# A change to a kernel

A Trainium2 kernel in raw Bass. Each change is traced through the code before it is run; then its result is given, and at the end why.

## The inputs

The reference program's inputs, by name, type and shape:

~~~text
r_dense_t: float32 [512, 256]
ids: int32 [512, 26]
tbl_0: float32 [1000, 64]
tbl_1: float32 [125000, 64]
tbl_2: float32 [1000, 64]
tbl_3: float32 [12500, 64]
tbl_4: float32 [12500, 64]
tbl_5: float32 [12500, 64]
tbl_6: float32 [1000, 64]
tbl_7: float32 [12500, 64]
tbl_8: float32 [1000, 64]
tbl_9: float32 [1250, 64]
tbl_10: float32 [125000, 64]
tbl_11: float32 [1250, 64]
tbl_12: float32 [1250, 64]
tbl_13: float32 [1000, 64]
tbl_14: float32 [1000, 64]
tbl_15: float32 [1250, 64]
tbl_16: float32 [1000, 64]
tbl_17: float32 [1250, 64]
tbl_18: float32 [125000, 64]
tbl_19: float32 [1000, 64]
tbl_20: float32 [1250, 64]
tbl_21: float32 [1000, 64]
tbl_22: float32 [12500, 64]
tbl_23: float32 [1000, 64]
tbl_24: float32 [1000, 64]
tbl_25: float32 [1000, 64]
W_top1: float32 [768, 512]
b_top1: float32 [512]
W_top2: float32 [512, 256]
b_top2: float32 [256]
W_top3: float32 [256, 1]
L0_rec_Wd: float32 [128, 256]
L0_rec_gd: float32 [128]
L0_rec_bd: float32 [128]
L0_rec_Ws: float32 [128, 64]
L0_rec_gs: float32 [128]
L0_rec_bs: float32 [128]
L0_rec_Wsi: float32 [32, 26]
L0_rec_gsi: float32 [32]
L0_rec_bsi: float32 [32]
L0_rec_Wl: float32 [512, 528]
L0_rec_gl: float32 [512]
L0_rec_bl: float32 [512]
~~~

## The kernel

This version passes the check below. Parts that the changes do not touch are left out, as marked.

~~~python
from contextlib import ExitStack
import numpy as np
import concourse.bass as bass
from concourse import mybir
ALU = mybir.AluOpType
ACT = mybir.ActivationFunctionType
AX = mybir.AxisListType
F32 = mybir.dt.float32
I32 = mybir.dt.int32
P = 128
VOCAB = [1000, 125000, 1000, 12500, 12500, 12500, 1000, 12500, 1000, 1250, 125000, 1250, 1250, 1000,
         1000, 1250, 1000, 1250, 125000, 1000, 1250, 1000, 12500, 1000, 1000, 1000]
NF = len(VOCAB)
D = 64
EW = 128
PR = 32
B = 512
CHUNKS = B // P
HALF = P // 2
TILES = HALF * NF // P
QUARTERS = 4
QB = HALF // QUARTERS
SLOTS = CHUNKS * QUARTERS
SPAN = 6
MAXD = 512
USED = 384
DENSE = 256
H1 = 512
H2 = 256
BANDS = 4
BAND = PR // BANDS
MOMENTS = PR + 2
KU = USED // P
KD = DENSE // P
EPS = 1e-5
def pair_pieces():
    pieces, at = [], 0
# ... lines 38 to 45 left out
PIECES = pair_pieces()
KZ = PIECES[-1][0] + 1
MOVES = 16 * (len(PIECES) + 1)
LAST_BY_SP = [piece for piece in PIECES if piece[0] % 2 == 0]
LAST_BY_ACT = [piece for piece in PIECES if piece[0] % 2 == 1]
def first_sample(t):
    return P * t // NF
def tiles_of(q):
    end = [-(-(q1 + 1) * QB * NF // P) for q1 in range(QUARTERS)]
    begin = end[q - 1] if q else 0
    return begin, end[q] - begin
def mix_parts(q):
    parts = []
    for t in range(TILES):
        lo = max(q * QB, first_sample(t))
        hi = min((q + 1) * QB, (P * (t + 1) - 1) // NF + 1)
        if lo < hi:
            parts.append((t, lo - first_sample(t), lo - q * QB, hi - lo))
    return parts
PACK = {}
# ... lines 66 to 69 left out
PACKED = max(end for _, end in PACK.values())
PAIR_PACK = {}
# ... lines 72 to 75 left out
PAIR_COLUMNS = max(end for _, end in PAIR_PACK.values())
def tower(nc, table, ids, offs, small, row_w, owner, dense_t, wd_t, pairs, wl, w1, w2, z_dram, s_dram, out):
    with ExitStack() as ctx:
        def sb(name, shape, dt=F32):
            return ctx.enter_context(nc.sbuf_tensor(name, shape, dt))
        def psum(name, shape):
            return ctx.enter_context(nc.psum_tensor(name, shape, F32))
        def sem(name):
            return ctx.enter_context(nc.semaphore(name))
        turn_ps = psum("turn_ps", [P, 512])
        quad_ps = psum("quad_ps", [P, 512])
        mix_ps = psum("mix_ps", [P, 512])
        dots_ps = psum("dots_ps", [P, 512])
        proj_ps = psum("proj_ps", [P, 2, 512])
        o_ps = psum("o_ps", [P, 512])
        o_turn_ps = psum("o_turn_ps", [P, 512])
        dense_ps = [o_ps[:], o_turn_ps[:], o_ps[:], o_turn_ps[:]]
        x_ps = dots_ps
        xsum_ps = dots_ps
        moment_ps = o_ps[0:MOMENTS, :]
        h1_ps = [quad_ps[:], mix_ps[:], turn_ps[:], proj_ps[:, 0, :]]
        h2_ps = [dots_ps[:], proj_ps[:, 1, :]]
        h2_last_ps = o_turn_ps
        y_ps = o_ps[:, 0:CHUNKS]
        ids_sb = sb("ids_sb", [P, CHUNKS * TILES * 2], I32)
        offs_sb = sb("offs_sb", [P, CHUNKS * TILES * 2], I32)
        rows_sb = sb("rows_sb", [P, CHUNKS * TILES * 2], I32)
        e_rows = sb("e_rows", [P, CHUNKS, TILES, 2 * D])
        e_unit = sb("e_unit", [P, TILES, 2 * D])
        e_cols = sb("e_cols", [P, 2, 4 * P])
        e_prod = sb("e_prod", [P, 4 * 2, D])
        var_n = sb("var_n", [P, 8])
        std_n = sb("std_n", [P, 8])
# ... lines 109 to 122 left out
        eye_sb, ws_sb, wsi_sb, gs_sb, gd_sb, bd_sb, gl_sb, bl_sb, b1_sb, b2_sb, w3_sb = (
            small_sb[:, begin:end] for begin, end in PACK.values())
# ... lines 125 to 159 left out
        w1_sb = sb("w1_sb", [P, KU + KD, H1])
        w2_sb = sb("w2_sb", [P, H1 // P, H2])
        o_sq = sb("o_sq", [P, MAXD])
        o_var = sb("o_var", [P, 1])
        o_std = sb("o_std", [P, 1])
        o_rstd = sb("o_rstd", [P, 1])
        o_unit = sb("o_unit", [P, USED])
        o_sb = sb("o_sb", [P, KU, B])
        h1_dense = sb("h1_dense", [P, H1 // P, B])
        h1_sb = sb("h1_sb", [P, H1 // P, B])
        h2_sb = sb("h2_sb", [P, H2 // P, B])
        y_out = sb("y_out", [P, CHUNKS])
        ids_in, small_in, mixw_in, dense_in = sem("ids_in"), sem("small_in"), sem("mixw_in"), sem("dense_in")
        w1_in, wl_in, w2_in, out_done = sem("w1_in"), sem("wl_in"), sem("w2_in"), sem("out_done")
        pairs_in, w1_dense_in = sem("pairs_in"), sem("w1_dense_in")
        gathered = [[sem(f"gathered{chunk}_{q}") for q in range(QUARTERS)] for chunk in range(CHUNKS)]
        rows_ready = sem("rows_ready")
        consts = sem("consts")
        prep_dve, prep_pe, prep_act = sem("prep_dve"), sem("prep_pe"), sem("prep_act")
        turned, cols_ready, quad_done, var_ready, std_ready, unit_ready = (
            sem(n) for n in ("turned", "cols_ready", "quad_done", "var_ready", "std_ready", "unit_ready"))
        mixed, f_ready, projected, sq_ready, ssq_ready, stdp_ready = (
            sem(n) for n in ("mixed", "f_ready", "projected", "sq_ready", "ssq_ready", "stdp_ready"))
        y_ready, x_placed, dotted, z_saved, z_moved = (
# ... lines 184 to 188 left out
        xsum_done, xsum_saved, pick_ready, moment_done, moment_saved, moment_ready = (
            sem(n) for n in ("xsum_done", "xsum_saved", "pick_ready", "moment_done", "moment_saved", "moment_ready"))
        o_done, osq_done, ostd_done, orstd_done, o_scaled, o_turned, o_saved, x_ready, moments_ready = (
            sem(n) for n in ("o_done", "osq_done", "ostd_done", "orstd_done", "o_scaled", "o_turned",
                             "o_saved", "x_ready", "moments_ready"))
        wl_summed, z_out = sem("wl_summed"), sem("z_out")
        dense_done, dense_saved, wl_mean_ready, wl_ready, h1_summed, o_saved_dve = (
            sem(n) for n in ("dense_done", "dense_saved", "wl_mean_ready", "wl_ready", "h1_summed", "o_saved_dve"))
        h1_done, h1_ready, h2_done, h2_ready, top_done, y_done = (
            sem(n) for n in ("h1_done", "h1_ready", "h2_done", "h2_ready", "top_done", "y_done"))
        block = ctx.enter_context(nc.Block())
        def place(s):
            return s // QUARTERS, s % QUARTERS
        def wait(eng, semaphore, count):
            if not isinstance(count, int) or count > 0:
                eng.wait_ge(semaphore, count)
        def is_last(chunk):
            return isinstance(chunk, int) and chunk == CHUNKS - 1
        def o_turned_to(chunk, j):
            if is_last(chunk) and j == KU - 1:
                return h1_ps[H1 // P - 1][:, 0:P]
            return o_turn_ps[:, P * j:P * (j + 1)]
        def read_piece(eng, chunk, pairs_on_rows, piece, semaphore):
            t, row, band, pair, number = piece
            eng.dma_start(pairs_on_rows[row:row + number, t, :, :],
                          z_dram[chunk, band, :, :].rearrange("(k p) (c g) -> (p c) k g", k=4, g=PR)[pair:pair + number, :, :]
                          ).then_inc(semaphore, 16)
        def read_moments(eng, chunk, semaphore):
            eng.dma_start(moments[0:PR, chunk, :, :], s_dram[chunk, :, :].rearrange("(k p) g -> p k g", k=4)
                          ).then_inc(semaphore, 16)
        @block.sync
        def _(sp):
            sp.dma_start(ids_sb[:], ids).then_inc(ids_in, 16)
            sp.dma_start(offs_sb[:], offs).then_inc(ids_in, 16)
            sp.dma_start(small_sb[:], small).then_inc(small_in, 16)
            sp.dma_start(wd_sb[:], wd_t).then_inc(dense_in, 16)
            sp.dma_start(dense_sb[:], dense_t).then_inc(dense_in, 16)
            sp.dma_start(w1_sb[:, KU:KU + KD, :], w1[:, KU:KU + KD, :]).then_inc(w1_dense_in, 16)
            sp.dma_start(row_w_sb[:], row_w).then_inc(mixw_in, 16)
            sp.dma_start(owner_sb[:], owner).then_inc(mixw_in, 16)
            sp.dma_start(pairs_sb[:], pairs).then_inc(pairs_in, 16)
            for q in range(3):
                sp.wait_ge(gathered[0][q], 32 * tiles_of(q)[1])
                begin, end = q * KZ // 3, (q + 1) * KZ // 3
                sp.dma_start(wl_sb[:, begin:end, :], wl[:, begin:end, :]).then_inc(wl_in, 16)
            sp.wait_ge(gathered[0][3], 32 * tiles_of(3)[1])
            sp.dma_start(w1_sb[:, 0:KU, :], w1[:, 0:KU, :]).then_inc(w1_in, 16)
            sp.dma_start(w2_sb[:], w2).then_inc(w2_in, 16)
            def write_z(chunk):
                sp.wait_ge(z_saved, chunk * QUARTERS + QUARTERS)
                mine = z_mine[:, bass.ds(chunk, 1), :, :]
                sp.dma_start(z_dram[bass.ds(chunk, 1), :, :, :].rearrange("s b p n -> p (s b) n"),
                             mine[:, :, 1:PR + 1, :].rearrange("p s (b c) g -> p (s b) (c g)", b=BANDS)).then_inc(z_out, 16)
                sp.dma_start(s_dram[bass.ds(chunk, 1), :, :].rearrange("s p g -> p (s g)"),
                             mine[:, :, 0, :].rearrange("p s g -> p (s g)")).then_inc(z_out, 16)
                sp.wait_ge(z_out, chunk * 32 + 32)
            def read_z(chunk):
                for piece in PIECES:
                    read_piece(sp, chunk, z_pairs, piece, z_moved)
                read_moments(sp, chunk, z_moved)
            write_z(0)
            read_z(0)
            for chunk in range(1, CHUNKS - 1):
                write_z(chunk)
                sp.wait_ge(o_done, chunk)
                sp.wait_ge(moments_ready, chunk)
                read_z(chunk)
            last = CHUNKS - 1
            sp.wait_ge(z_saved, SLOTS)
            sp.dma_start(z_dram[last, :, :, :].rearrange("b p n -> p b n"),
                         z_mine[:, last, 1:PR + 1, :].rearrange("p (b c) g -> p b (c g)", b=BANDS)).then_inc(z_last_out, 16)
            sp.wait_ge(z_last_out, 16)
            for piece in LAST_BY_SP:
                read_piece(sp, last, z_last, piece, z_last_in[piece[0]])
            sp.wait_ge(s_last_out, 16)
            read_moments(sp, last, s_last_in)
            sp.wait_ge(y_done, 1)
            sp.dma_start(out, y_out[:]).then_inc(out_done, 16)
            sp.wait_ge(out_done, 16)
        @block.gpsimd
        def _(pool):
            pool.memset(ones[:], 1.0).then_inc(consts, 1)
            pool.memset(eps[:], EPS).then_inc(consts, 1)
            pool.memset(gram[:], 0.0).then_inc(consts, 1)
            pool.memset(proj_w[:], 0.0).then_inc(consts, 1)
            pool.memset(feats[:, :, :, 0], 1.0).then_inc(consts, 1)
            pool.wait_ge(rows_ready, 1)
            def after_round(i):
                if i >= 1:
                    pool.wait_ge(dotted, i)
                elif i == 0:
                    pool.wait_ge(mixed, 1)
            for chunk in range(CHUNKS):
                for q in range(QUARTERS):
                    after_round(chunk * QUARTERS + q - 2)
                    t0, nt = tiles_of(q)
                    for t in range(t0, t0 + nt):
                        for ab in range(2):
                            col = (chunk * TILES + t) * 2 + ab
                            pool.indirect_dma_start(
                                out=e_rows[:, chunk, t, D * ab:D * (ab + 1)], out_offset=None, in_=table,
                                in_offset=bass.IndirectOffsetOnAxis(ap=rows_sb[:, col:col + 1], axis=0),
                            ).then_inc(gathered[chunk][q], 16)
        @block.tensor
        def _(pe):
# ... lines 294 to 296 left out
            pe.matmul(quad_ps[:, 0:PR], ones[0:NF, :], wsi_c[:], start=True, stop=True).then_inc(prep_pe, 1)
            pe.transpose(turn_ps[:, 0:D], ws_c[:], eye_sb[0:D, 0:D]).then_inc(prep_pe, 1)
            pe.wait_ge(prep_act, 2)
            pe.matmul(mix_ps[:, 0:D], ws_rows[:].rearrange("p a d -> p (a d)"), ws_rows[:, 0, :], start=True,
                      stop=True).then_inc(prep_pe, 1)
            pe.wait_ge(prep_act, 3)
            pe.transpose(o_turn_ps[0:D, 0:EW], ws_grows[:], eye_sb).then_inc(prep_pe, 1)
            pe.wait_ge(dense_in, 32)
            pe.wait_ge(prep_dve, 3)
            for j in range(KD):
                mm = pe.matmul(x_ps[:], wd_c[:, j, :], dense_sb[:, j, :], start=(j == 0), stop=(j == KD - 1))
            mm.then_inc(prep_pe, 1)
            def top_dense(j):
                if j >= 2:
                    pe.wait_ge(dense_saved, j - 1)
                for c in range(KD):
                    mm = pe.matmul(dense_ps[j], w1_sb[:, KU + c, P * j:P * (j + 1)], dense_sb[:, c, :],
                                   start=(c == 0), stop=(c == KD - 1))
                mm.then_inc(dense_done, 1)
            pe.wait_ge(w1_dense_in, 16)
            top_dense(0)
            pe.wait_ge(prep_act, 6)
            pe.matmul(proj_ps[:, 1, :], ones[:], x_sq[:], start=True, stop=True).then_inc(prep_pe, 1)
            def sum_x():
                pe.wait_ge(x_ready, 1)
                pe.matmul(xsum_ps[:], ones[:], x_sb[:], start=True, stop=True).then_inc(xsum_done, 1)
            def weigh_moments(first, number):
                pe.wait_ge(wl_in, 16 * 3)
                pe.wait_ge(pick_ready, 1)
                pe.wait_ge(dense_saved, H1 // P)
                for c in range(first, first + number):
                    mm = pe.matmul(moment_ps, pick[:, c, :], wl_sb[:, c, :], start=(c == 0), stop=(c == KZ - 1))
                if first + number == KZ:
                    mm.then_inc(moment_done, 1)
            def turn(s):
                chunk, q = place(s)
                t0, nt = tiles_of(q)
                pe.wait_ge(gathered[chunk][q], 32 * nt)
                wait(pe, cols_ready, s)
                for t in range(nt):
                    mm = pe.transpose(turn_ps[:, P * t:P * (t + 1)], e_rows[:, chunk, t0 + t, :], eye_sb)
                mm.then_inc(turned, 1)
            def mix(s):
                _, q = place(s)
                pe.wait_ge(unit_ready, s + 1)
                wait(pe, f_ready, 2 * s)
                for n, (t, lo, at, number) in enumerate(mix_parts(q)):
                    mm = pe.matmul(mix_ps[:, PR * at:PR * (at + number)], e_unit[:, t, :],
                                   mixw_sb[:, t, lo:lo + number, :].rearrange("k b p -> k (b p)"),
                                   start=(n == 0), stop=(n == len(mix_parts(q)) - 1), skip_group_check=True)
                mm.then_inc(mixed, 1)
            def quad(s):
                _, q = place(s)
                _, nt = tiles_of(q)
                pe.wait_ge(cols_ready, s + 1)
                wait(pe, var_ready, s)
                for t in range(nt):
                    mm = pe.matmul(quad_ps[:, P * t:P * (t + 1)], e_cols[:, q % 2, P * t:P * (t + 1)], gram[:],
                                   start=True, stop=True)
                mm.then_inc(quad_done, 1)
            def dots(s):
                _, q = place(s)
                if s == 0:
                    pe.wait_ge(xsum_saved, 1)
                pe.wait_ge(y_ready, 2 * s + 2)
                pe.wait_ge(x_placed, s + 1)
                wait(pe, z_saved, s)
                for g in range(2 * QB // 4):
                    for k in range(4):
                        f = feats[:, q % 2, 4 * g + k, :]
                        mm = pe.matmul(dots_ps[PR * k:PR * (k + 1), (PR + 1) * g:(PR + 1) * (g + 1)], f[:, 2:PR + 2],
                                       f[:, 0:PR + 1], start=True, stop=True)
                mm.then_inc(dotted, 1)
            def project(s, ab):
                _, q = place(s)
                wait(pe, y_ready, 2 * s - 1 + ab)
                pe.wait_ge(f_ready, 2 * s + ab + 1)
                pe.matmul(proj_ps[:, ab, :], proj_w[:], f_sb[:, q % 2, ab, :], start=True,
                          stop=True).then_inc(projected, 1)
            def linear(chunk, part=range(KZ + 1)):
                pe.wait_ge(wl_ready, KZ)
                pe.wait_ge(moment_ready, 1)
                wait(pe, o_scaled, chunk)
                if not is_last(chunk):
                    pe.wait_ge(z_moved, chunk * MOVES + MOVES)
                pairs_on_rows, moments_on_rows = (z_last, moment_last) if is_last(chunk) else (z_pairs, moment_cols)
                for c in part:
                    if is_last(chunk) and c < KZ:
                        pe.wait_ge(z_last_in[c], 16 * sum(piece[0] == c for piece in PIECES))
                    if c < KZ:
                        pe.matmul(o_ps[:], pairs_on_rows[:, c, :, :].rearrange("p k g -> p (k g)"), wl_sb[:, c, :],
                                  start=(c == 0), stop=False)
                    else:
                        pe.wait_ge(moments_ready, chunk + 1)
                        pe.matmul(o_ps[:], moments_on_rows[:], moment_w[:], start=False, stop=True).then_inc(o_done, 1)
            def turn_o(chunk):
                pe.wait_ge(o_scaled, chunk + 1)
                wait(pe, o_saved, chunk)
                if is_last(chunk):
                    pe.wait_ge(h1_summed, H1 // P)
                for j in range(KU):
                    mm = pe.transpose(o_turned_to(chunk, j), o_unit[:, P * j:P * (j + 1)], eye_sb)
                mm.then_inc(o_turned, 1)
            def top_1(j, first, number):
                for c in range(KU):
                    mm = pe.matmul(h1_ps[j][:, P * first:P * (first + number)], w1_sb[:, c, P * j:P * (j + 1)],
                                   o_sb[:, c, P * first:P * (first + number)], start=(c == 0), stop=(c == KU - 1))
                return mm
            for i in range(SLOTS - 1):
                turn(i)
                if i >= 1:
                    project(i - 1, 0)
                quad(i)
                if i >= 1:
                    project(i - 1, 1)
                mix(i)
                if i == 1:
                    sum_x()
                if i < 3:
                    top_dense(i + 1)
                if i == 3:
                    weigh_moments(0, 3)
                if i == 4:
                    weigh_moments(3, KZ - 3)
                if i in (6, 10):
                    linear(i // 4 - 1, range(0, 3))
                if i in (7, 11):
                    linear(i // 4 - 1, range(3, KZ + 1))
                if i in (9, 13):
                    turn_o(i // 4 - 2)
                if i == SLOTS - 2:
                    linear(CHUNKS - 2, range(0, 4))
                    project(i, 0)
                    project(i, 1)
                if i >= 1:
                    dots(i - 1)
            last = SLOTS - 1
            turn(last)
            quad(last)
            linear(CHUNKS - 2, range(4, KZ + 1))
            mix(last)
            dots(last - 1)
            project(last, 0)
            project(last, 1)
            pe.wait_ge(w1_in, 16)
            pe.wait_ge(o_saved, CHUNKS - 2)
            pe.wait_ge(var_ready, SLOTS)
            pe.wait_ge(cols_ready, SLOTS)
            top_1(0, 0, CHUNKS - 2)
            turn_o(CHUNKS - 2)
            top_1(1, 0, CHUNKS - 2)
            top_1(2, 0, CHUNKS - 2)
            dots(last)
            pe.wait_ge(o_saved, CHUNKS - 1)
            for j in range(3):
                top_1(j, CHUNKS - 2, 1).then_inc(h1_done, 1)
            top_1(3, 0, CHUNKS - 1).then_inc(h1_done, 1)
            def top_2(first, number, turn, part=range(H1 // P)):
                for c in part:
                    pe.wait_ge(h1_ready, H1 // P * turn + c + 1)
                    for j in range(H2 // P):
                        to = (h2_last_ps[:, P * j:P * (j + 1)] if turn else h2_ps[j][:, P * first:P * (first + number)])
                        mm = pe.matmul(to, w2_sb[:, c, P * j:P * (j + 1)],
                                       h1_sb[:, c, P * first:P * (first + number)],
                                       start=(c == 0 and not (turn and j)),
                                       stop=(c == H1 // P - 1), skip_group_check=True)
                        if c == H1 // P - 1:
                            mm.then_inc(h2_done, 1)
            def top_3(first, number, turn):
                pe.wait_ge(h2_ready, H2 // P * (turn + 1))
                for chunk in range(first, first + number):
                    for c in range(H2 // P):
                        mm = pe.matmul(y_ps[:, chunk:chunk + 1], h2_sb[:, c, P * chunk:P * (chunk + 1)], w3_sb[:, c:c + 1],
                                       start=(c == 0), stop=(c == H2 // P - 1))
                return mm
            pe.wait_ge(w2_in, 16)
            pe.wait_ge(z_saved, SLOTS)
            top_2(0, CHUNKS - 1, 0, range(0, 2))
            linear(CHUNKS - 1)
            top_2(0, CHUNKS - 1, 0, range(2, 3))
            turn_o(CHUNKS - 1)
            top_2(0, CHUNKS - 1, 0, range(3, 4))
            pe.wait_ge(o_saved, CHUNKS)
            pe.wait_ge(o_saved_dve, 1)
            for j in range(H1 // P):
                top_1(j, CHUNKS - 1, 1).then_inc(h1_done, 1)
            top_2(CHUNKS - 1, 1, 1)
            top_3(0, CHUNKS - 1, 0)
            top_3(CHUNKS - 1, 1, 1).then_inc(top_done, 1)
        @block.scalar
        def _(act):
            act.wait_ge(consts, 5)
            act.activation(x_std[:, 0:1], eps[:, 0:1], ACT.Sqrt)
            act.wait_ge(small_in, 16)
            act.wait_ge(prep_pe, 1)
            for half in range(2):
                for ab in range(2):
                    last = act.copy(f_sb[D:P, half, ab, :].rearrange("p (b q) -> p b q", q=PR),
                                    quad_ps[D:P, 0:PR].unsqueeze(1).to_broadcast([P - D, QB, PR]))
            last.then_inc(prep_act, 1)
            act.wait_ge(prep_pe, 2)
            act.copy(ws_rows[:], turn_ps[:, 0:D].unsqueeze(1).to_broadcast([P, 2, D])).then_inc(prep_act, 1)
            act.activation(ws_grows[:], turn_ps[:, 0:D], ACT.Copy, scale=gs_sb[:, 0:1]).then_inc(prep_act, 1)
            act.wait_ge(prep_pe, 3)
            act.copy(gram[0:D, 0:D], mix_ps[0:D, 0:D])
            act.copy(gram[D:P, D:P], mix_ps[D:P, 0:D]).then_inc(prep_act, 1)
            act.wait_ge(prep_pe, 4)
            act.copy(proj_w[D:D + 1, :], ws_sb[D:D + 1, :])
            act.copy(proj_w[0:D, :], o_turn_ps[0:D, 0:EW]).then_inc(prep_act, 1)
            act.wait_ge(prep_pe, 5)
            act.activation(x_sq[:], x_ps[:], ACT.Square).then_inc(prep_act, 1)
            act.wait_ge(prep_pe, 6)
            act.activation(x_std[:], proj_ps[:, 1, :], ACT.Sqrt, bias=eps[:, 0:1], scale=1.0 / EW).then_inc(prep_act, 1)
            def save_dense(j):
                act.wait_ge(dense_done, j + 1)
                act.copy(h1_dense[:, j, :], dense_ps[j]).then_inc(dense_saved, 1)
            save_dense(0)
            def square(s, ab):
                wait(act, ssq_ready, 2 * (s - 1) + ab + 1)
                act.wait_ge(projected, 2 * s + ab + 1)
                act.activation(y_sq[:, QB * ab:QB * (ab + 1), :].rearrange("p b q -> p (b q)"),
                               proj_ps[:, ab, :], ACT.Square).then_inc(sq_ready, 1)
            def save_cols(s):
                _, q = place(s)
                _, nt = tiles_of(q)
                act.wait_ge(turned, s + 1)
                wait(act, quad_done, s - 1)
                act.copy(e_cols[:, q % 2, 0:P * nt], turn_ps[:, 0:P * nt]).then_inc(cols_ready, 1)
            def save_f(s):
                _, q = place(s)
                act.wait_ge(mixed, s + 1)
                wait(act, projected, 2 * s - 2)
                for ab in range(2):
                    act.copy(f_sb[0:D, q % 2, ab, :], mix_ps[D * ab:D * (ab + 1), :]).then_inc(f_ready, 1)
            def root_n(s):
                act.wait_ge(var_ready, s + 1)
                act.activation(std_n[:], var_n[:], ACT.Sqrt, bias=eps[:, 0:1], scale=1.0 / EW).then_inc(std_ready, 1)
            def root_p(s):
                act.wait_ge(ssq_ready, 2 * s + 2)
                act.activation(std_p[:], var_p[:], ACT.Sqrt, bias=eps[:, 0:1], scale=1.0 / PR).then_inc(stdp_ready, 1)
# ... lines 537 to 545 left out
            def save_z(s):
                chunk, q = place(s)
                act.wait_ge(dotted, s + 1)
                n = 2 * QB // 4
                act.copy(z_mine[:, bass.ds(chunk, 1), :, n * q:n * (q + 1)].rearrange("p s c g -> p (s c) g"),
                         dots_ps[:, 0:(PR + 1) * n].rearrange("p (g c) -> p c g", c=PR + 1)).then_inc(z_saved, 1)
            def save_xsum():
                act.wait_ge(xsum_done, 1)
                act.copy(moments[PR:PR + 1, :, :, :].rearrange("p s k g -> p (s k g)"),
                         xsum_ps[PR:PR + 1, :]).then_inc(xsum_saved, 1)
            def save_moment_w():
                act.wait_ge(moment_done, 1)
                act.activation(moment_w[:], moment_ps, ACT.Copy, scale=gsi_m[0:MOMENTS, :]).then_inc(moment_saved, 1)
            def gain_wl(first, number):
                act.wait_ge(wl_mean_ready, 1)
                act.wait_ge(moment_done, 1)
                for c in range(first, first + number):
                    act.activation(wl_sb[:, c, :], wl_sb[:, c, :], ACT.Identity, bias=wl_bias[:, c:c + 1],
                                   scale=wl_gain[:, c:c + 1]).then_inc(wl_ready, 1)
            def take_moments(chunk):
                if is_last(chunk):
                    act.wait_ge(s_last_in, 16)
                else:
                    act.wait_ge(z_moved, chunk * MOVES + MOVES)
                    wait(act, o_done, chunk)
                act.copy((moment_last if is_last(chunk) else moment_cols)[:],
                         moments[:, chunk, :, :].rearrange("p k g -> p (k g)")).then_inc(moments_ready, 1)
            def square_o(chunk):
                act.wait_ge(o_done, chunk + 1)
                act.activation(o_sq[:], o_ps[:], ACT.Square, accum_out=o_var[:]).then_inc(osq_done, 1)
            def root_o(chunk):
                act.wait_ge(osq_done, chunk + 1)
                act.activation(o_std[:], o_var[:], ACT.Sqrt, bias=eps[:, 0:1], scale=1.0 / MAXD).then_inc(ostd_done, 1)
            def scale_o(chunk):
                act.wait_ge(orstd_done, chunk + 1)
                act.activation(o_unit[:], o_ps[:, 0:USED], ACT.Copy, scale=o_rstd[:, 0:1]).then_inc(o_scaled, 1)
            def save_o(chunk):
                act.wait_ge(o_turned, chunk + 1)
                for j in range(KU - 1 if is_last(chunk) else KU):
                    last_copy = act.activation(o_sb[:, j, P * chunk:P * (chunk + 1)], o_turned_to(chunk, j),
                                               ACT.Identity, bias=bl_sb[:, j:j + 1], scale=gl_sb[:, j:j + 1])
                last_copy.then_inc(o_saved, 1)
            def end_round(i):
                square(i, 1)
                place_x(i)
                root_p(i)
            for i in range(SLOTS - 1):
# ... lines 593 to 600 left out
                    save_xsum()
                if i < 3:
                    save_dense(i + 1)
                if i == 4:
                    save_moment_w()
                if i == 5:
                    gain_wl(0, KZ)
                if i in (6, 10, 14):
                    take_moments((i - 6) // 4)
                if i in (8, 12):
                    square_o(i // 4 - 2)
                    root_o(i // 4 - 2)
                    scale_o(i // 4 - 2)
                if i in (9, 13):
                    save_o(i // 4 - 2)
                if i == SLOTS - 2:
                    square(i, 0)
                    end_round(i)
                if i >= 1:
                    save_z(i - 1)
            last = SLOTS - 1
            save_cols(last)
            root_n(last)
# ... lines 624 to 627 left out
            save_z(last - 1)
            square(last, 0)
            square(last, 1)
            root_p(last)
            save_o(CHUNKS - 2)
            save_z(last)
            act.wait_ge(z_saved, SLOTS)
            act.dma_start(s_dram[CHUNKS - 1, :, :], z_mine[:, CHUNKS - 1, 0, :]).then_inc(s_last_out, 16)
            def relu_1(j, first, number, turn):
                act.wait_ge(h1_summed, H1 // P * turn + j + 1)
                at = slice(P * first, P * (first + number))
                act.activation(h1_sb[:, j, at], h1_dense[:, j, at], ACT.Relu,
                               bias=b1_sb[:, j:j + 1]).then_inc(h1_ready, 1)
            def relu_2(j, first, number, turn):
                act.wait_ge(h2_done, H2 // P * 2 if turn else j + 1)
                at = slice(P * first, P * (first + number))
                act.activation(h2_sb[:, j, at], h2_last_ps[:, P * j:P * (j + 1)] if turn else h2_ps[j][:, at], ACT.Relu,
                               bias=b2_sb[:, j:j + 1]).then_inc(h2_ready, 1)
            for j in range(3):
                relu_1(j, 0, CHUNKS - 1, 0)
            act.wait_ge(z_last_out, 16)
            for piece in LAST_BY_ACT:
                read_piece(act, CHUNKS - 1, z_last, piece, z_last_in[piece[0]])
            relu_1(3, 0, CHUNKS - 1, 0)
            take_moments(CHUNKS - 1)
            square_o(CHUNKS - 1)
            root_o(CHUNKS - 1)
            scale_o(CHUNKS - 1)
            save_o(CHUNKS - 1)
            relu_2(0, 0, CHUNKS - 1, 0)
            for j in range(H1 // P):
                relu_1(j, CHUNKS - 1, 1, 1)
            for j in range(H2 // P):
                relu_2(j, CHUNKS - 1, 1, 1)
            act.wait_ge(top_done, 1)
            act.copy(y_out[:], y_ps).then_inc(y_done, 1)
        @block.vector
        def _(dve):
            links = [0]
            def link(instruction):
                links[0] += 1
                instruction.then_inc(chain, 1)
                dve.wait_ge(chain, links[0])
            def centre(out, in_, mean, width):
                link(dve.tensor_reduce(mean, in_, AX.X, ALU.add))
                link(dve.tensor_scalar(mean, mean, 1.0 / width, None, ALU.mult))
                return dve.tensor_tensor(out, in_, mean.unsqueeze(2).to_broadcast(list(in_.shape)), ALU.subtract)
            dve.wait_ge(ids_in, 32)
            dve.tensor_tensor(rows_sb[:], ids_sb[:], offs_sb[:], ALU.add).then_inc(rows_ready, 1)
            dve.wait_ge(small_in, 16)
            centre(ws_c[:].unsqueeze(1), ws_sb[0:D, :].unsqueeze(1), ws_mean[:], EW).then_inc(prep_dve, 1)
# ... lines 679 to 690 left out
            def norm_x():
                dve.wait_ge(prep_act, 7)
                link(dve.reciprocal(x_rstd[:], x_std[:]))
                link(dve.tensor_tensor(x_unit[:], x_ps[:], x_rstd[:], ALU.mult))
                dve.tensor_scalar(x_sb[:], x_unit[:], gd_sb[:, 0:1], bd_sb[:, 0:1], ALU.mult,
                                  ALU.add).then_inc(x_ready, 1)
            def variance_p(s, ab):
                wait(dve, stdp_ready, s)
                dve.wait_ge(sq_ready, 2 * s + ab + 1)
                dve.tensor_reduce(var_p[:, QB * ab:QB * (ab + 1)], y_sq[:, QB * ab:QB * (ab + 1), :], AX.X,
                                  ALU.add).then_inc(ssq_ready, 1)
            def variance_n(s):
                chunk, q = place(s)
                t0, nt = tiles_of(q)
                dve.wait_ge(quad_done, s + 1)
                wait(dve, std_ready, s)
                dve.wait_ge(gathered[chunk][q], 32 * nt)
                dve.tensor_tensor(e_prod[:, 0:2 * nt, :].rearrange("p a d -> p (a d)"), quad_ps[:, 0:P * nt],
                                  e_rows[:, chunk, t0:t0 + nt, :].rearrange("p t d -> p (t d)"), ALU.mult).then_inc(prod_done, 1)
                dve.wait_ge(prod_done, s + 1)
                dve.tensor_reduce(var_n[:, 0:2 * nt], e_prod[:, 0:2 * nt, :], AX.X, ALU.add).then_inc(var_ready, 1)
            def invert_p(s):
                dve.wait_ge(stdp_ready, s + 1)
                dve.reciprocal(rstd_p[:], std_p[:]).then_inc(rstdp_done, 1)
            def norm_p(s):
                _, q = place(s)
                wide = [P, QB, PR]
                dve.wait_ge(rstdp_done, s + 1)
                wait(dve, dotted, s - 1)
                for ab in range(2):
                    dve.tensor_tensor(feats[:, q % 2, QB * ab:QB * (ab + 1), 2:PR + 2],
                                      proj_ps[:, ab, :].rearrange("p (b q) -> p b q", q=PR),
                                      rstd_p[:, QB * ab:QB * (ab + 1)].unsqueeze(2).to_broadcast(wide),
                                      ALU.mult).then_inc(y_ready, 1)
            def norm_n(s):
# ... lines 726 to 731 left out
                dve.tensor_tensor(e_unit[:, t0:t0 + nt, :].rearrange("p t (a d) -> p (t a) d", d=D),
                                  e_rows[:, chunk, t0:t0 + nt, :].rearrange("p t (a d) -> p (t a) d", d=D),
                                  rstd_n[:, 0:2 * nt].unsqueeze(2).to_broadcast([P, 2 * nt, D]),
                                  ALU.mult).then_inc(unit_ready, 1)
            def mean_wl(first, number):
                dve.wait_ge(wl_in, 16 * 3)
                dve.tensor_reduce(wl_mean[:, first:first + number], wl_sb[:, first:first + number, :], AX.X,
                                  ALU.add).then_inc(wl_summed, 1)
                if first + number == KZ:
                    dve.wait_ge(wl_summed, 2)
                    link(dve.tensor_scalar(wl_mean[:], wl_mean[:], -1.0 / MAXD, None, ALU.mult))
                    dve.tensor_tensor(wl_bias[:], wl_mean[:], wl_gain[:], ALU.mult).then_inc(wl_mean_ready, 1)
            def choose_moments():
                dve.wait_ge(pairs_in, 16)
                shape = [P, KZ, MOMENTS]
                link(dve.tensor_tensor(pick_p[:], is_p.rearrange("p (k m) -> p k m", m=MOMENTS),
                                       bsi_c.unsqueeze(2).to_broadcast(shape), ALU.mult))
                link(dve.tensor_tensor(pick_c[:], is_c.rearrange("p (k m) -> p k m", m=MOMENTS),
                                       bsi_p.unsqueeze(2).to_broadcast(shape), ALU.mult))
                link(dve.tensor_tensor(pick[:], pick_p[:], pick_c[:], ALU.add))
                link(dve.tensor_tensor(one_w[:], bsi_p, bsi_c, ALU.mult))
                dve.tensor_scalar(pick[:, :, MOMENTS - 1], one_w[:], float(EW), None, ALU.mult).then_inc(pick_ready, 1)
                link(dve.tensor_tensor(wl_gain[:], gsi_p, gsi_c, ALU.mult))
            def centre_moment_w():
                dve.wait_ge(moment_saved, 1)
                link(dve.tensor_reduce(moment_mean[:], moment_w[:], AX.X, ALU.add))
                link(dve.tensor_scalar(moment_mean[:], moment_mean[:], 1.0 / MAXD, None, ALU.mult))
                dve.tensor_scalar(moment_w[:], moment_w[:], moment_mean[:, 0:1], None,
                                  ALU.subtract).then_inc(moment_ready, 1)
            def invert_o(chunk):
                dve.wait_ge(ostd_done, chunk + 1)
                dve.reciprocal(o_rstd[:], o_std[:]).then_inc(orstd_done, 1)
            def save_o(chunk):
                j = KU - 1
                dve.wait_ge(o_turned, chunk + 1)
                dve.tensor_scalar(o_sb[:, j, P * chunk:P * (chunk + 1)], o_turned_to(chunk, j),
                                  gl_sb[:, j:j + 1], bl_sb[:, j:j + 1], ALU.mult, ALU.add).then_inc(o_saved_dve, 1)
            def scale_o(chunk):
                dve.wait_ge(orstd_done, chunk + 1)
                dve.tensor_scalar(o_unit[:], o_ps[:, 0:USED], o_rstd[:, 0:1], None, ALU.mult).then_inc(o_scaled, 1)
            def relu_2(j, first, number):
                dve.wait_ge(h2_done, j + 1)
                at = slice(P * first, P * (first + number))
                dve.tensor_scalar(h2_sb[:, j, at], h2_ps[j][:, at], b2_sb[:, j:j + 1], 0.0, ALU.add,
                                  ALU.max).then_inc(h2_ready, 1)
            for i in range(SLOTS):
                variance_n(i)
                if 1 <= i < SLOTS - 1:
                    variance_p(i - 1, 0)
                norm_n(i)
                if 1 <= i < SLOTS - 1:
                    variance_p(i - 1, 1)
                    invert_p(i - 1)
                    norm_p(i - 1)
                if i == SLOTS - 2:
                    variance_p(i, 0)
                    variance_p(i, 1)
                    invert_p(i)
                    norm_p(i)
                if i == 0:
                    norm_x()
                if i in (8, 12):
                    invert_o(i // 4 - 2)
                if i == 1:
                    choose_moments()
                if i == 3:
                    mean_wl(0, 3)
                if i == 4:
                    mean_wl(3, KZ - 3)
                if i == 5:
                    centre_moment_w()
            last = SLOTS - 1
            invert_o(CHUNKS - 2)
            scale_o(CHUNKS - 2)
            variance_p(last, 0)
            variance_p(last, 1)
            invert_p(last)
            norm_p(last)
            def add_dense(first, number, turn):
                for j in range(H1 // P):
                    dve.wait_ge(h1_done, H1 // P * turn + j + 1)
                    at = slice(P * first, P * (first + number))
                    dve.tensor_tensor(h1_dense[:, j, at], h1_ps[j][:, at], h1_dense[:, j, at],
                                      ALU.add).then_inc(h1_summed, 1)
            add_dense(0, CHUNKS - 1, 0)
            invert_o(CHUNKS - 1)
            save_o(CHUNKS - 1)
            relu_2(1, 0, CHUNKS - 1)
            add_dense(CHUNKS - 1, 1, 1)
def kernel(**inputs):
    import concourse.bacc as bacc
    from concourse.bass_utils import run_bass_kernel_spmd
    a = {k: np.asarray(v) for k, v in inputs.items()}
    def by_partition(m):
        return np.ascontiguousarray(m.reshape(-1, P, m.shape[1]).transpose(1, 0, 2))
    def columns(v):
        return np.ascontiguousarray(v.reshape(-1, P).T)
    order = np.arange(B).reshape(CHUNKS, 2, QUARTERS, QB // 4, 4).transpose(0, 4, 2, 1, 3).reshape(-1)
    small = np.zeros((P, PACKED), np.float32)
    def put(name, v):
        begin, end = PACK[name]
        small[:v.shape[0], begin:end] = v
# ... lines 834 to 850 left out
    first = np.array([first_sample(t) for t in range(TILES)])[:, None]
    owner = ((sample - first)[:, :, None] == np.arange(SPAN)).astype(np.float32).transpose(1, 0, 2)
    p_of, c_of = np.zeros((P, KZ), int), np.zeros((P, KZ), int)
    for t, row, band, pair, number in PIECES:
# ... lines 855 to 880 left out
        "wl": wl,
        "w1": by_partition(np.concatenate([w1[:USED], w1[MAXD:]])),
        "w2": by_partition(a["W_top2"]),
    }
    nc = bacc.Bacc("TRN2", target_bir_lowering=False, num_devices=1)
    args = [nc.dram_tensor(f"{name}_dram", v.shape, mybir.dt.from_np(v.dtype), kind="ExternalInput").ap()
            for name, v in arrays.items()]
    args.append(nc.dram_tensor("z_dram", (CHUNKS, BANDS, P, BAND * PR), F32).ap())
    args.append(nc.dram_tensor("s_dram", (CHUNKS, P, PR), F32).ap())
    args.append(nc.dram_tensor("out_dram", (P, CHUNKS), F32, kind="ExternalOutput").ap())
    tower(nc, *args)
    r = run_bass_kernel_spmd(nc, [{f"{name}_dram": v for name, v in arrays.items()}], core_ids=[0])
    y = np.empty((B, 1), np.float32)
    y[order, 0] = r.results[0]["out_dram"].T.reshape(-1)
    return y
~~~

## The check

Each version is built for the chip and then run in the instruction-level simulator with its race detector on. The run must end, and the outputs must be finite and agree with the reference within bounds. A version can fail by a data race, a semaphore race, a deadlock, NaN or inf, wrong values, a read of memory that it has not written, or a refusal by the build. The simulator fills memory that was never written with NaN and refuses most reads of bytes that still belong to an earlier tile.

## Change 1, to the kernel above

~~~diff
--- before.py
+++ after.py
@@ -96,7 +96,9 @@
         h1_ps = [quad_ps[:], mix_ps[:], turn_ps[:], proj_ps[:, 0, :]]
         h2_ps = [dots_ps[:], proj_ps[:, 1, :]]
         h2_last_ps = o_turn_ps
-        y_ps = o_ps[:, 0:CHUNKS]
+        h1_early_ps = o_turn_ps
+        y_ps = dots_ps[0:1, P * (CHUNKS - 1):P * CHUNKS]
+        y_early_ps = proj_ps[0:1, 0, :]
         ids_sb = sb("ids_sb", [P, CHUNKS * TILES * 2], I32)
         offs_sb = sb("offs_sb", [P, CHUNKS * TILES * 2], I32)
         rows_sb = sb("rows_sb", [P, CHUNKS * TILES * 2], I32)
@@ -168,7 +170,7 @@
         h1_dense = sb("h1_dense", [P, H1 // P, B])
         h1_sb = sb("h1_sb", [P, H1 // P, B])
         h2_sb = sb("h2_sb", [P, H2 // P, B])
-        y_out = sb("y_out", [P, CHUNKS])
+        y_out = sb("y_out", [1, B])
         ids_in, small_in, mixw_in, dense_in = sem("ids_in"), sem("small_in"), sem("mixw_in"), sem("dense_in")
         w1_in, wl_in, w2_in, out_done = sem("w1_in"), sem("wl_in"), sem("w2_in"), sem("out_done")
         pairs_in, w1_dense_in = sem("pairs_in"), sem("w1_dense_in")
@@ -196,6 +198,7 @@
             sem(n) for n in ("dense_done", "dense_saved", "wl_mean_ready", "wl_ready", "h1_summed", "o_saved_dve"))
         h1_done, h1_ready, h2_done, h2_ready, top_done, y_done = (
             sem(n) for n in ("h1_done", "h1_ready", "h2_done", "h2_ready", "top_done", "y_done"))
+        early_done, early_added, top_early_done = (sem(n) for n in ("early_done", "early_added", "top_early_done"))
         block = ctx.enter_context(nc.Block())
         def place(s):
             return s // QUARTERS, s % QUARTERS
@@ -262,7 +265,7 @@
                 read_piece(sp, last, z_last, piece, z_last_in[piece[0]])
             sp.wait_ge(s_last_out, 16)
             read_moments(sp, last, s_last_in)
-            sp.wait_ge(y_done, 1)
+            sp.wait_ge(y_done, 2)
             sp.dma_start(out, y_out[:]).then_inc(out_done, 16)
             sp.wait_ge(out_done, 16)
         @block.gpsimd
@@ -392,6 +395,10 @@
             def turn_o(chunk):
                 pe.wait_ge(o_scaled, chunk + 1)
                 wait(pe, o_saved, chunk)
+                if chunk == 1:
+                    pe.wait_ge(early_added, 1)
+                if chunk == 2:
+                    pe.wait_ge(early_added, 3)
                 if is_last(chunk):
                     pe.wait_ge(h1_summed, H1 // P)
                 for j in range(KU):
@@ -402,6 +409,13 @@
                     mm = pe.matmul(h1_ps[j][:, P * first:P * (first + number)], w1_sb[:, c, P * j:P * (j + 1)],
                                    o_sb[:, c, P * first:P * (first + number)], start=(c == 0), stop=(c == KU - 1))
                 return mm
+            def top_early(chunk, j):
+                pe.wait_ge(w1_in, 16)
+                pe.wait_ge(o_saved, chunk + 1)
+                for c in range(KU):
+                    mm = pe.matmul(h1_early_ps[:, P * j:P * (j + 1)], w1_sb[:, c, P * j:P * (j + 1)],
+                                   o_sb[:, c, P * chunk:P * (chunk + 1)], start=(c == 0), stop=(c == KU - 1))
+                return mm
             for i in range(SLOTS - 1):
                 turn(i)
                 if i >= 1:
@@ -409,6 +423,17 @@
                 quad(i)
                 if i >= 1:
                     project(i - 1, 1)
+                if i in (6, 10, 14):
+                    linear(i // 4 - 1, range(0, 2))
+                if i in (7, 11):
+                    linear(i // 4 - 1, range(3, 5))
+                if i in (8, 12):
+                    turn_o(i // 4 - 2)
+                if i in (9, 13):
+                    top_early(i // 4 - 2, 0)
+                    top_early(i // 4 - 2, 1)
+                if i == 12:
+                    top_early(0, 3).then_inc(early_done, 1)
                 mix(i)
                 if i == 1:
                     sum_x()
@@ -418,39 +443,37 @@
                     weigh_moments(0, 3)
                 if i == 4:
                     weigh_moments(3, KZ - 3)
-                if i in (6, 10):
-                    linear(i // 4 - 1, range(0, 3))
+                if i in (6, 10, 14):
+                    linear(i // 4 - 1, range(2, 3))
                 if i in (7, 11):
-                    linear(i // 4 - 1, range(3, KZ + 1))
+                    linear(i // 4 - 1, range(5, KZ + 1))
                 if i in (9, 13):
-                    turn_o(i // 4 - 2)
+                    top_early(i // 4 - 2, 2).then_inc(early_done, 1)
                 if i == SLOTS - 2:
-                    linear(CHUNKS - 2, range(0, 4))
                     project(i, 0)
                     project(i, 1)
                 if i >= 1:
                     dots(i - 1)
             last = SLOTS - 1
             turn(last)
+            linear(CHUNKS - 2, range(3, 4))
             quad(last)
             linear(CHUNKS - 2, range(4, KZ + 1))
+            dots(last - 1)
             mix(last)
-            dots(last - 1)
             project(last, 0)
             project(last, 1)
             pe.wait_ge(w1_in, 16)
-            pe.wait_ge(o_saved, CHUNKS - 2)
             pe.wait_ge(var_ready, SLOTS)
             pe.wait_ge(cols_ready, SLOTS)
-            top_1(0, 0, CHUNKS - 2)
             turn_o(CHUNKS - 2)
-            top_1(1, 0, CHUNKS - 2)
-            top_1(2, 0, CHUNKS - 2)
+            pe.wait_ge(o_saved, CHUNKS - 1)
+            pe.wait_ge(f_ready, 2 * SLOTS)
+            for j in range(2):
+                top_1(j, CHUNKS - 2, 1).then_inc(h1_done, 1)
             dots(last)
-            pe.wait_ge(o_saved, CHUNKS - 1)
-            for j in range(3):
-                top_1(j, CHUNKS - 2, 1).then_inc(h1_done, 1)
-            top_1(3, 0, CHUNKS - 1).then_inc(h1_done, 1)
+            top_1(2, CHUNKS - 2, 1).then_inc(h1_done, 1)
+            top_1(3, 1, CHUNKS - 2).then_inc(h1_done, 1)
             def top_2(first, number, turn, part=range(H1 // P)):
                 for c in part:
                     pe.wait_ge(h1_ready, H1 // P * turn + c + 1)
@@ -464,24 +487,21 @@
                             mm.then_inc(h2_done, 1)
             def top_3(first, number, turn):
                 pe.wait_ge(h2_ready, H2 // P * (turn + 1))
-                for chunk in range(first, first + number):
-                    for c in range(H2 // P):
-                        mm = pe.matmul(y_ps[:, chunk:chunk + 1], h2_sb[:, c, P * chunk:P * (chunk + 1)], w3_sb[:, c:c + 1],
-                                       start=(c == 0), stop=(c == H2 // P - 1))
+                for c in range(H2 // P):
+                    mm = pe.matmul(y_ps if turn else y_early_ps[:, P * first:P * (first + number)], w3_sb[:, c:c + 1],
+                                   h2_sb[:, c, P * first:P * (first + number)], start=(c == 0), stop=(c == H2 // P - 1))
                 return mm
             pe.wait_ge(w2_in, 16)
             pe.wait_ge(z_saved, SLOTS)
-            top_2(0, CHUNKS - 1, 0, range(0, 2))
+            top_2(0, CHUNKS - 1, 0)
             linear(CHUNKS - 1)
-            top_2(0, CHUNKS - 1, 0, range(2, 3))
+            top_3(0, CHUNKS - 1, 0).then_inc(top_early_done, 1)
             turn_o(CHUNKS - 1)
-            top_2(0, CHUNKS - 1, 0, range(3, 4))
             pe.wait_ge(o_saved, CHUNKS)
             pe.wait_ge(o_saved_dve, 1)
             for j in range(H1 // P):
                 top_1(j, CHUNKS - 1, 1).then_inc(h1_done, 1)
             top_2(CHUNKS - 1, 1, 1)
-            top_3(0, CHUNKS - 1, 0)
             top_3(CHUNKS - 1, 1, 1).then_inc(top_done, 1)
         @block.scalar
         def _(act):
@@ -607,11 +627,11 @@
                     gain_wl(0, KZ)
                 if i in (6, 10, 14):
                     take_moments((i - 6) // 4)
+                if i in (7, 11):
+                    square_o(i // 4 - 1)
+                    root_o(i // 4 - 1)
+                    scale_o(i // 4 - 1)
                 if i in (8, 12):
-                    square_o(i // 4 - 2)
-                    root_o(i // 4 - 2)
-                    scale_o(i // 4 - 2)
-                if i in (9, 13):
                     save_o(i // 4 - 2)
                 if i == SLOTS - 2:
                     square(i, 0)
@@ -634,6 +654,7 @@
             act.wait_ge(z_saved, SLOTS)
             act.dma_start(s_dram[CHUNKS - 1, :, :], z_mine[:, CHUNKS - 1, 0, :]).then_inc(s_last_out, 16)
             def relu_1(j, first, number, turn):
+                act.wait_ge(early_added, 3)
                 act.wait_ge(h1_summed, H1 // P * turn + j + 1)
                 at = slice(P * first, P * (first + number))
                 act.activation(h1_sb[:, j, at], h1_dense[:, j, at], ACT.Relu,
@@ -649,18 +670,18 @@
             for piece in LAST_BY_ACT:
                 read_piece(act, CHUNKS - 1, z_last, piece, z_last_in[piece[0]])
             relu_1(3, 0, CHUNKS - 1, 0)
+            relu_2(0, 0, CHUNKS - 1, 0)
             take_moments(CHUNKS - 1)
             square_o(CHUNKS - 1)
             root_o(CHUNKS - 1)
             scale_o(CHUNKS - 1)
             save_o(CHUNKS - 1)
-            relu_2(0, 0, CHUNKS - 1, 0)
             for j in range(H1 // P):
                 relu_1(j, CHUNKS - 1, 1, 1)
             for j in range(H2 // P):
                 relu_2(j, CHUNKS - 1, 1, 1)
             act.wait_ge(top_done, 1)
-            act.copy(y_out[:], y_ps).then_inc(y_done, 1)
+            act.copy(y_out[:, P * (CHUNKS - 1):B], y_ps).then_inc(y_done, 1)
         @block.vector
         def _(dve):
             links = [0]
@@ -774,6 +795,14 @@
                 at = slice(P * first, P * (first + number))
                 dve.tensor_scalar(h2_sb[:, j, at], h2_ps[j][:, at], b2_sb[:, j:j + 1], 0.0, ALU.add,
                                   ALU.max).then_inc(h2_ready, 1)
+            early = [0]
+            def add_early(chunk, j, number):
+                early[0] += 1
+                dve.wait_ge(early_done, early[0])
+                at = slice(P * chunk, P * (chunk + 1))
+                dve.tensor_tensor(h1_dense[:, j:j + number, at],
+                                  h1_early_ps[:, P * j:P * (j + number)].rearrange("p (j b) -> p j b", b=P),
+                                  h1_dense[:, j:j + number, at], ALU.add).then_inc(early_added, 1)
             for i in range(SLOTS):
                 variance_n(i)
                 if 1 <= i < SLOTS - 1:
@@ -790,8 +819,12 @@
                     norm_p(i)
                 if i == 0:
                     norm_x()
-                if i in (8, 12):
-                    invert_o(i // 4 - 2)
+                if i in (7, 11):
+                    invert_o(i // 4 - 1)
+                if i in (9, 13):
+                    add_early(i // 4 - 2, 0, 3)
+                if i == 12:
+                    add_early(0, 3, 1)
                 if i == 1:
                     choose_moments()
                 if i == 3:
@@ -810,13 +843,15 @@
             def add_dense(first, number, turn):
                 for j in range(H1 // P):
                     dve.wait_ge(h1_done, H1 // P * turn + j + 1)
-                    at = slice(P * first, P * (first + number))
+                    at = slice(P * (first if turn or j < 3 else 1), P * (first + number))
                     dve.tensor_tensor(h1_dense[:, j, at], h1_ps[j][:, at], h1_dense[:, j, at],
                                       ALU.add).then_inc(h1_summed, 1)
-            add_dense(0, CHUNKS - 1, 0)
+            add_dense(CHUNKS - 2, 1, 0)
+            relu_2(1, 0, CHUNKS - 1)
             invert_o(CHUNKS - 1)
             save_o(CHUNKS - 1)
-            relu_2(1, 0, CHUNKS - 1)
+            dve.wait_ge(top_early_done, 1)
+            dve.tensor_copy(y_out[:, 0:P * (CHUNKS - 1)], y_early_ps[:, 0:P * (CHUNKS - 1)]).then_inc(y_done, 1)
             add_dense(CHUNKS - 1, 1, 1)
 def kernel(**inputs):
     import concourse.bacc as bacc
@@ -887,9 +922,9 @@
             for name, v in arrays.items()]
     args.append(nc.dram_tensor("z_dram", (CHUNKS, BANDS, P, BAND * PR), F32).ap())
     args.append(nc.dram_tensor("s_dram", (CHUNKS, P, PR), F32).ap())
-    args.append(nc.dram_tensor("out_dram", (P, CHUNKS), F32, kind="ExternalOutput").ap())
+    args.append(nc.dram_tensor("out_dram", (1, B), F32, kind="ExternalOutput").ap())
     tower(nc, *args)
     r = run_bass_kernel_spmd(nc, [{f"{name}_dram": v for name, v in arrays.items()}], core_ids=[0])
     y = np.empty((B, 1), np.float32)
-    y[order, 0] = r.results[0]["out_dram"].T.reshape(-1)
+    y[order, 0] = r.results[0]["out_dram"].reshape(-1)
     return y
~~~

### Trace

1. Hunks in order.
   - Names: `h1_early_ps = o_turn_ps`; `y_ps` moves to `dots_ps[0:1, 384:512]`; `y_early_ps = proj_ps[0:1, 0, :]`.
   - `y_out` becomes [1, 512]. New semaphores are `early_done`, `early_added` and `top_early_done`. SP waits `y_done` 2.
   - PE: `turn_o` gains waits on `early_added`; `top_early` is added; the pieces of `linear` and `turn_o` move; `dots(last - 1)` goes before `mix(last)`; `top_1` ranges shrink; `top_3` swaps operands and is split.
   - ACT: `square_o`/`root_o`/`scale_o` at 7 and 11, `save_o` at 8 and 12; `relu_1` waits `early_added`; `relu_2(0, ...)` moves up; the last copy writes 128 columns.
   - DVE: `add_early`, `invert_o` at 7 and 11, narrower `add_dense`, `relu_2(1)` earlier, and a copy of `y_early_ps`.
   - Host: `out_dram` is (1, B), read flat.

2. Does each chunk still get all four column groups of layer 1? Chunk 0: `top_early(0, 0..2)` at i=9 and `top_early(0, 3)` at i=12. Chunk 1: `top_early(1, 0..2)` at 13, and j=3 through `top_1(3, 1, CHUNKS - 2)`, which writes columns 128:384. Chunk 2: `top_1(0..2, 2, 1)` plus that same j=3 call. `add_dense` uses `first if turn or j < 3 else 1`, so 256:384 for j<3 and 128:384 for j=3. Each part is added exactly once.

3. Counts of the early chain. `early_done` reaches 1 at i=9, 2 at i=12, 3 at i=13; `add_early` waits 1, 2, 3 in that order. `turn_o(1)` at i=12 overwrites columns 0:384 after `early_added` 1; `turn_o(2)` waits 3; `relu_1` waits 3. These address overlaps close.

4. Could the moved pieces of `linear` hang? At i=6, chunk 0 needs `z_moved` from `read_z(0)`, issued after `write_z(0)`, whose `z_saved` 4 comes from ACT's round 4. At i=10, `o_scaled` 1 comes from ACT's round 7. At i=14, `z_saved` 12 comes from ACT's round 12 and `o_scaled` 2 from round 11. At i=7, `linear(0)` ends before `dots(6)`, and ACT's `square_o(0)` precedes its `save_z(6)`, so no cycle forms. In the tail, `dots(14)` needs `z_saved` 14, given by `save_z(13)` in ACT's round 14. Part of ACT's tail is left out, but the printed chain does not circle.

5. Is the bank of `o_turn_ps` kept to one engine at i=12 and 13? `top_early(0, 3)` writes 384:512 straight after `turn_o(1)`, waiting only `w1_in` 16 and `o_saved` 1. ACT's `save_o(1)` reads 0:384; the call of `save_f` in its loop is left out, so a wait on `mixed` before it cannot be quoted. DVE's `add_early(0, 3, 1)` reads 384:512 after `early_done` 2, with no printed wait on `o_saved` 2. At i=13 `top_early(1, 0)` writes 0:128; its PE neighbours wait for `var_ready` 13 and `y_ready` 24, both incremented by DVE before `add_early(0, 3, 1)`, and no wait asks for `early_added` 2. The Trainium skill's PSUM page says two engines on one bank and quadrant at once collide, even at disjoint columns and for two reads. The bytes are disjoint, and DVE's add normally runs well before the i=13 matmuls, so this is a possible bank conflict.

6. New operands of `top_3`. Stationary `w3_sb[:, c:c + 1]` is [128, 1], moving `h2_sb[:, c, 0:384]` is [128, 384], output [1, 384] in fp32: one bank, start partition 0. `tensor_copy` on DVE reads PSUM and writes SBUF, which is legal. `y_out` is written in 0:384 by DVE and 384:512 by ACT, each incrementing `y_done`, so 2 means both. `h2_ready` reaches 2 through ACT's `relu_2(0)` and DVE's `relu_2(1)`; only then does the early `top_3` start.

7. Is bank `proj_ps` 0 free when `top_3(0, 3, 0)` writes it? `h1_ps[3]` is `proj_ps[:, 0, :]`. DVE's `add_dense` for j=3 gives `h1_summed` 4, `relu_1(3)` waits on it, and `top_2` waits `h1_ready` 4. The write is ordered after the old reader.

8. Who writes that bank next, before DVE reads `y_early_ps`? After `top_3(0, CHUNKS - 1, 0).then_inc(top_early_done, 1)` PE issues `turn_o(CHUNKS - 1)`. For j=2, `o_turned_to` returns `h1_ps[H1 // P - 1][:, 0:P]`, which is `proj_ps[:, 0, 0:128]` on all 128 partitions. Partition 0, columns 0:128 is exactly the y of chunk 0. The waits of `turn_o(3)` are `o_scaled` 4, `o_saved` 3 and `h1_summed` 4; none waits for DVE's copy.

9. Could DVE copy before that transpose? Its order is `invert_o(CHUNKS - 1)`, `save_o(CHUNKS - 1)`, `dve.wait_ge(top_early_done, 1)`, then `tensor_copy`. `save_o` itself waits `o_turned` 4, the increment at the end of `turn_o(3)`. So the copy follows the transpose on every schedule, and columns 0:128 hold row 0 of the transposed `o_unit`. A transpose overwrites; these are finite normalised values. `y_out[0, 0:128]` is wrong for 128 samples. Columns 128:384 survive.

10. Is a data race met at the same place? The transpose and the copy are ordered through `o_turned`, so the overlapping bytes do not race. `top_1(3, 3, 1)` writes columns 384:512 of the same bank after `o_saved_dve` 1, which precedes the copy on DVE, so that bank pair is unordered. PE first has three column groups of matmuls to do, against one short copy, so actual overlap is unlikely.

11. Remaining places. `top_3` of turn 1 writes `dots_ps` after `h2_ready` 4, past ACT's `relu_2(0)`. The added wait on `f_ready` 32 protects `mix_ps` before `top_1(1, 2, 1)`, and `top_1(2, ...)` on `turn_ps` follows `cols_ready` 16. These close.

12. Weighing: steps 8 and 9 destroy the y of chunk 0 on every schedule, with finite data and all waits met. The unordered bank pairs of steps 5 and 10 depend on timing or on how strictly banks are tracked, and are the main alternative. The forecast is that the run ends with finite, wrong values for the first 128 outputs in kernel order.

Verdict before the run: it gives wrong values (chance of passing: 3 in 100).

### Result

The version failed with a data race.

~~~text
PsumBankConflict: PSUM bank conflict (core 0): Activation READ(o_turn_ps) and the earlier DVE READ(o_turn_ps) both use PSUM bank 7, partitions 0-31, and nothing orders them: the earlier instruction is DVE instruction #151 and engine Activation is only synchronized with DVE instructions through #147.
Prior Instruction I-2446 : DVE TensorTensor wait:S[early_done]>=2 out=[dt.float32@h1_dense_set+1536:[[2048, 128], [1, 128]]] in=[dt.float32@o_turn_ps_set+384:[[512, 128], [1, 128]], dt.float32@h1_dense_set+1536:[[2048, 128], [1, 128]]] op=AluOpType.add  update:S[early_added]++1
Current Instruction I-1947 : ACT Activation wait:S[o_turned]>=2 out=[dt.float32@o_sb_set+128:[[1536, 128], [1, 128]]] in=[dt.float32@o_turn_ps_set:[[512, 128], [1, 128]], dt.float32@small_sb_set+294:[[305, 128], [1, 1]], dt.float32@small_sb_set+291:[[305, 128], [1, 1]], 0] func=ActivationFunctionType.Identity 
~~~

## Trying a fix

Step 5 found this pair: I-2446 is `add_early(0, 3, 1)`, I-1947 the first copy of ACT's `save_o(1)`. The repair finishes that add before `turn_o(1)`, moving its matmul to round 10. Steps 8 to 10 name a second fault, cured by copying `y_early_ps` before `turn_o(3)`.

~~~diff
--- before.py
+++ after.py
@@ -397,5 +397,5 @@
                 wait(pe, o_saved, chunk)
                 if chunk == 1:
-                    pe.wait_ge(early_added, 1)
+                    pe.wait_ge(early_added, 2)
                 if chunk == 2:
                     pe.wait_ge(early_added, 3)
@@ -433,5 +433,6 @@
                     top_early(i // 4 - 2, 0)
                     top_early(i // 4 - 2, 1)
-                if i == 12:
+                if i == 10:
+                    pe.wait_ge(early_added, 1)
                     top_early(0, 3).then_inc(early_done, 1)
                 mix(i)
@@ -497,4 +498,5 @@
             linear(CHUNKS - 1)
             top_3(0, CHUNKS - 1, 0).then_inc(top_early_done, 1)
+            pe.wait_ge(y_done, 1)
             turn_o(CHUNKS - 1)
             pe.wait_ge(o_saved, CHUNKS)
@@ -824,5 +826,5 @@
                 if i in (9, 13):
                     add_early(i // 4 - 2, 0, 3)
-                if i == 12:
+                if i == 10:
                     add_early(0, 3, 1)
                 if i == 1:
@@ -850,7 +852,7 @@
             relu_2(1, 0, CHUNKS - 1)
             invert_o(CHUNKS - 1)
-            save_o(CHUNKS - 1)
             dve.wait_ge(top_early_done, 1)
             dve.tensor_copy(y_out[:, 0:P * (CHUNKS - 1)], y_early_ps[:, 0:P * (CHUNKS - 1)]).then_inc(y_done, 1)
+            save_o(CHUNKS - 1)
             add_dense(CHUNKS - 1, 1, 1)
 def kernel(**inputs):
~~~

`turn_o(1)` now waits for both adds of chunk 0, so ACT's read follows them through `o_turned`; the early counts stay 1, 2, 3. PE waits `y_done` 1 before the transpose that reuses `proj_ps`, and ACT's increment comes later, after `top_done`. The new waits could deadlock, but DVE's copy needs only `top_3`, and its round-9 add needs only matmuls already issued. The left-out lines of the ACT loop remain the main risk. Chance of passing: 87 in 100.

The patched version passed the check.

The pass confirms that the check meets no fault in the patched version, which was not run on a chip. The patch cures the fault. No run tested the `y_done` hunk alone. That wait gives up overlap of DVE's copy with all three transposes, though just `j == 2` reuses the bank. "DVE's copy needs only `top_3`" is false: the copy also follows `invert_o(CHUNKS - 1)`, hence `ostd_done` 4. `top_early(0, 3)` is three matmuls, not one.

## Why change 1 failed

Two engines may not touch the same PSUM bank and quadrant with nothing ordering them, even if both only read. The Trainium skill's PSUM page measures ScalarE reads against VectorE reads on one bank and quadrant raising `PSUM_COLLISION`, with wrong data, at disjoint columns too. Whether these two reads overlap in time on a chip is not run. Before the change no printed line of DVE read `o_turn_ps`, so ACT's `save_o` had no other reader beside it in the printed code.

The trace in hindsight. Step 5 named both readers but measured the gap against the wrong partner, "DVE's add normally runs well before the i=13 matmuls", and called the conflict possible. Step 12 said such pairs "depend on timing or on how strictly banks are tracked".

Following ACT would have pointed to it: `save_o(1)` itself waits only `o_turned`, given before `top_early(0, 3)`, while the add follows `norm_p(11)` on DVE. Part of ACT's loop is left out, so it is the message, with ACT synchronized only through DVE instruction #147, that settles that no earlier wait orders the pair. The PSUM page cited in step 5 already counts two reads. The pair also sits in round 12, long before the tail, so ranking steps 8 and 9 first reversed the order in which faults are met.

The overwrite of steps 8 and 9 holds by the code but was never run, since the simulator stopped earlier. In the patched version the wait on `y_done` 1 puts DVE's copy before the transposes, and so before the later matmuls of step 10.

To carry over. When a change gives a second engine an access to a PSUM bank and quadrant that another engine already reads or writes, look for a chain of waits that orders the two accesses, disjoint columns or not. In forecasting which fault the check reports first, rank an unordered pair in an early round above a certain wrong value in the tail.
